# A change to a kernel

A Trainium2 kernel in raw Bass. Each change is traced through the code before it is run; then its result is given, and at the end why.

## The inputs

The reference program's inputs, by name, type and shape:

~~~text
L0_attn_x: float32 [4, 2048, 512]
L0_attn_ln_g: float32 [512]
L0_attn_ln_b: float32 [512]
L0_attn_W_qkv: float32 [512, 1536]
L0_attn_b_qkv: float32 [1536]
L0_attn_W_gate: float32 [512, 512]
L0_attn_b_gate: float32 [512]
L0_attn_W_proj: float32 [512, 512]
L0_attn_b_proj: float32 [512]
L0_ffn_U1: float32 [512, 128]
L0_ffn_V1: float32 [128, 2048]
L0_ffn_b1: float32 [2048]
L0_ffn_U2: float32 [2048, 128]
L0_ffn_V2: float32 [128, 512]
L0_ffn_b2: float32 [512]
~~~

## The kernel

This version passes the check below. Parts that the changes do not touch are left out, as marked.

~~~python
import concourse.bass as bass
from concourse import mybir
from contextlib import ExitStack
F32 = mybir.dt.float32
F32R = mybir.dt.float32r
ALU = mybir.AluOpType
ACT = mybir.ActivationFunctionType
AX = mybir.AxisListType
P = 128
BATCHES = 4
SEQ = 2048
DM = 512
HEAD = 32
DFF = 2048
RANK = 128
KT = DM // P
HPG = P // HEAD
FT = DFF // P
PAIRS = FT // 2
CHUNKS = BATCHES * SEQ // P
POSITIONS = SEQ // P
GROUP = 2 * P
GROUPS = CHUNKS // 2
EPS = 1e-5
NH = DM // HEAD
class Chunk:
    def __init__(self, p, off):
        self.p, self.off = p, off
        self.slot = off % 4
        self.half = off % 2
        m = 4 * p + off if isinstance(p, int) else None
        self.exists = m is None or 0 <= m < CHUNKS
        self.first = m is not None and m < BATCHES
        self.row = (p + off // 4) * P
    def done(self, per=1, i=1):
        return self.p * (4 * per) + (per * self.off + i)
    def dmas(self):
        return self.p * 16 + 16 * (self.off // 4 + 1)
class Group:
    def __init__(self, p, off):
        self.p, self.off = p, off
        g = 2 * p + off if isinstance(p, int) else None
        self.exists = g is None or 0 <= g < GROUPS
    def done(self, per=1, i=1):
        return self.p * (2 * per) + (per * self.off + i)
    def chunk(self, a):
        return Chunk(self.p, 2 * self.off + a)
def wait(eng, sem, value):
    if isinstance(value, int) and value <= 0:
        return
    eng.wait_ge(sem, value)
def steps(eng, step):
    for p in (0, 1):
        for b in range(4):
            step(p, b)
    with eng.Fori(2, POSITIONS - 1) as p:
        for b in range(4):
            step(p, b)
    for p in (POSITIONS - 1, POSITIONS):
        for b in range(4):
            step(p, b)
def block_kernel(nc, x, ln_g, ln_b, w_qkv, b_qkv, w_gate, b_gate, w_proj, b_proj,
                 u1, v1, b1, u2, v2, b2, out, carry_dram):
    ctx = ExitStack()
    with ctx:
        def sb(name, shape, dt=F32):
            return ctx.enter_context(nc.sbuf_tensor(name, shape, dt))
        def sb_over(name, over, shape, dt):
            with nc.sbuf_tensor(name, shape, F32) as first:
                pass
            return first, sb(over, shape, dt)
        def sem(name):
            return ctx.enter_context(nc.semaphore(name))
# ... lines 74 to 79 left out
        GATE, KEY, QUERY, VALUE = range(4)
# ... lines 81 to 117 left out
        h_hi = sb("h_hi", [P, 2, 2 * GROUP], F32R)
        h_full, h_lo = sb_over("h_full", "h_lo", [P, 2, 2 * GROUP], F32R)
        lnb_wide = probs[:, 0, :].rearrange("p (k n) -> p k n", k=KT)
        def bank(name):
            return ctx.enter_context(nc.psum_tensor(name, [P, DM], F32))
        ps_a = bank("ps_a")
        ps_b = bank("ps_b")
        ps_t = bank("ps_t")
        ps_c = bank("ps_c")
        ps_d = bank("ps_d")
        ps_h = [bank("ps_h0"), bank("ps_h1")]
        ps_q = bank("ps_q")
        names = """vectors_turned cols_ready stage_hi stage_lo stage_bias consts_pool state_zero query_zero
# ... lines 131 to 138 left out
            y_done x1_steps x1_small z1_ready x1b_ready tx_done x1t_hi_ready x1t_ready
            p_done pt_hi_ready pt_ready h_done h_full_ready h_hi_ready h_lo_ready
            qacc_done qt_hi_ready qt_ready result_done result_ready carry_in""".split()
        s = {n: sem(n) for n in names}
        x_in = [sem(f"x_in{i}") for i in range(4)]
# ... lines 144 to 147 left out
        wg_v = w_gate.rearrange("(k p) n -> k p n", p=P)
        tiles = [(wg_v[k, :, :], wx_hi[:, k, GATE, :], wx_lo[:, k, GATE, :], None, None) for k in range(KT)]
        for group, third in ((KEY, 1), (QUERY, 0), (VALUE, 2)):
            tiles += [(wq_v[k, :, third * DM:(third + 1) * DM], wx_hi[:, k, group, :],
                       wx_lo[:, k, group, :], k, group) for k in range(KT)]
        wp_v = w_proj.rearrange("(k p) n -> k p n", p=P)
        tiles += [(wp_v[k, :, :], wp_hi[:, k, :], wp_lo[:, k, :], None, None) for k in range(KT)]
        flat = "p k n -> p (k n)"
        tiles.append((u1.rearrange("(k p) n -> p k n", p=P), u1_hi[:, :, :].rearrange(flat),
                      u1_lo[:, :, :].rearrange(flat), None, None))
        for i in range(FT // 4):
            four = slice(4 * i, 4 * i + 4)
            tiles.append((v1[:, i * DM:(i + 1) * DM], v1_hi[:, four, :].rearrange(flat),
                          v1_lo[:, four, :].rearrange(flat), None, None))
        for i in range(FT // 4):
            four = slice(4 * i, 4 * i + 4)
            tiles.append((u2[i * DM:(i + 1) * DM, :].rearrange("(k p) n -> p k n", p=P),
                          u2_hi[:, four, :].rearrange(flat), u2_lo[:, four, :].rearrange(flat), None, None))
        tiles.append((v2, v2_hi[:, :], v2_lo[:, :], None, None))
        FIRST = 4 * KT
        early_tiles = range(FIRST, FIRST + 3)
        late_tiles = [range(FIRST + 3, FIRST + 9), range(FIRST + 9, len(tiles))]
        def stage(t):
            i = t % 6
            return x1s[:, i, :] if i < 4 else h_full[:, i - 4, :]
        with_bias = [t for t, tile in enumerate(tiles) if tile[4] is not None]
        bias_order = [KEY, QUERY, VALUE]
        bias_banks = [ps_c, ps_d, ps_h[0]]
        block = ctx.enter_context(nc.Block())
        @block.sync
        def _(sp):
            def load_x(c):
                if not c.exists:
                    return
                wait(sp, s["x1_steps"], Chunk(c.p, c.off - 4).done(3, 1))
                sp.dma_start(xs[:, c.slot, :], x[c.slot, bass.ds(c.row, P), :]).then_inc(x_in[c.slot], 16)
            def store(c):
                sp.wait_ge(s["result_ready"], c.done())
                sp.dma_start(out[c.slot, bass.ds(c.row, P), :], x1s[:, c.slot, :]).then_inc(stored[c.slot], 16)
            at = 0
# ... lines 188 to 191 left out
            def load_tiles(ts):
                for t in ts:
                    src, slot = tiles[t][0], stage(t)
                    if t >= 6:
                        sp.wait_ge(s["stage_lo"], t - 5)
                        used = sum(w <= t - 6 for w in with_bias)
                        if used:
                            sp.wait_ge(s["stage_bias"], used)
                    dst = slot if len(src.shape) == 2 else slot.rearrange("p (k n) -> p k n", k=src.shape[1])
                    sp.dma_start(dst, src).then_inc(stage_in[t % 6], 16)
            load_x(Chunk(0, 0))
            load_tiles(range(8))
            load_x(Chunk(0, 1))
            load_tiles(range(8, FIRST))
            load_x(Chunk(0, 2))
            load_tiles(range(FIRST, FIRST + 6))
            def step(p, b):
                if isinstance(p, int) and 4 * p + b < 2:
                    load_tiles((range(FIRST + 6, FIRST + 9), range(FIRST + 9, len(tiles)))[b])
                if b % 2:
                    g = Group(p, (b - 5) // 2)
                    for a in range(2):
                        if g.exists:
                            store(g.chunk(a))
                c = Chunk(p, b)
                if c.exists:
                    sp.wait_ge(s["den_steps"], c.done(6, 2))
                    sp.dma_start(carry_dram[c.slot:c.slot + 1, :], key_sums[P - 1:P, :])\
                        .then_inc(carry_out[c.slot], 16)
                after = Chunk(p, b + 1)
                if after.exists and not after.first:
                    sp.wait_ge(carry_out[c.slot], c.dmas())
                    sp.dma_start(key_sums[:, :], carry_dram[after.slot:after.slot + 1, :].broadcast_to([P, DM]))\
                        .then_inc(s["carry_in"], 16)
                load_x(Chunk(p, b + 3))
            steps(sp, step)
            for i in range(4):
                sp.wait_ge(stored[i], 16 * POSITIONS)
                sp.wait_ge(carry_out[i], 16 * POSITIONS)
        @block.gpsimd
        def _(pool):
            E = nc.gpsimd
# ... lines 234 to 247 left out
            def tiny(out_, a, b, op, sem_):
                E.tensor_tensor(out_, a, b, op).then_inc(sem_, 1)
# ... lines 250 to 266 left out
            def add_bias(c):
                if c.exists:
                    pool.wait_ge(s["z_ready"], c.done())
                    E.tensor_tensor(xs[:, c.slot, :], xs[:, c.slot, :], bias_proj[:, :], ALU.add)\
                        .then_inc(s["xb_ready"], 1)
# ... lines 272 to 276 left out
            def h_tail(g, i):
                pool.wait_ge(s["h_hi_ready"], g.done(PAIRS, i + 1))
                E.tensor_tensor(h_lo[:, i % 2, :], h_full[:, i % 2, :], h_hi[:, i % 2, :].bitcast(F32),
                                ALU.subtract).then_inc(s["h_lo_ready"], 1)
            def step(p, b):
                n, c, d = Chunk(p, b), Chunk(p, b - 1), Chunk(p, b - 2)
                ffn = Group(p, (b - 3) // 2) if b % 2 else Group(p, (b - 4) // 2)
                pairs = range(4) if b % 2 else range(4, 8)
                if d.exists:
                    pool.wait_ge(s["z1_ready"], d.done())
                    E.tensor_tensor(x1s[:, d.slot, :], x1s[:, d.slot, :], bias_out[:, :], ALU.add)\
                        .then_inc(s["x1b_ready"], 1)
                if c.exists:
                    if c.first:
                        pool.wait_ge(s["query_zero"], 2)
                    if d.exists:
                        pool.wait_ge(s["x1b_ready"], d.done())
                    if Chunk(p, b + 1).exists:
                        pool.wait_ge(s["x_small"], Chunk(p, b + 1).done(6, 6))
                    elif n.exists:
                        pool.wait_ge(s["x1_small"], d.done(2, 2))
                    for j in range(HPG):
                        rows = slice(HEAD * j, HEAD * (j + 1))
                        pool.wait_ge(s["query_bd_hi_ready"], c.done(HPG, j + 1))
                        if j:
                            pool.wait_ge(s["query_bd_ready"], c.done(HPG, j))
                        E.tensor_tensor(query_bd_lo[rows, :, j, :], query_t[rows, :, :],
                                        query_bd_hi[rows, :, j, :].bitcast(F32), ALU.subtract)\
                            .then_inc(s["query_bd_ready"], 1)
                    pool.wait_ge(s["query_bd_ready"], c.done(HPG, HPG))
                if ffn.exists and b % 2 == 0:
                    h_tail(ffn, pairs[0])
                if n.exists:
                    eps_wide = eps_col[:, :].broadcast_to([P, DM])
                    pool.wait_ge(s["key_steps"], n.done(3, 3))
                    E.tensor_tensor(keys[:, n.half, :], keys[:, n.half, :], eps_wide, ALU.add)\
                        .then_inc(s["key_ready"], 1)
                    pool.wait_ge(s["query_steps"], n.done(3, 3))
                    E.tensor_tensor(queries[:, :], queries[:, :], eps_wide, ALU.add)\
                        .then_inc(s["query_ready"], 1)
                if ffn.exists:
                    if b % 2:
                        h_tail(ffn, pairs[0])
                    h_tail(ffn, pairs[1])
                add_bias(Chunk(p, b + 1))
                if n.exists:
                    pool.wait_ge(s["key_hi_ready"], n.done())
                    E.tensor_tensor(key_lo[:, :], keys[:, n.half, :], key_hi[:, :].bitcast(F32),
                                    ALU.subtract).then_inc(s["key_lo_ready"], 1)
                if ffn.exists:
                    h_tail(ffn, pairs[2])
                    h_tail(ffn, pairs[3])
                if c.exists:
                    pool.wait_ge(s["x1_steps"], c.done(3, 3))
                    wait(pool, s["z1_ready"], d.done())
                    tiny(small1[:, 0:1], moments1[:, 1:2], eps_col[:, :], ALU.add, s["x1_small"])
                    pool.wait_ge(s["x1_small"], c.done(2, 1))
                    tiny(small1[:, 1:2], small1[:, 0:1], minus_half[:, :], ALU.pow, s["x1_small"])
                small_stats(Chunk(p, b + 2))
            steps(pool, step)
        @block.scalar
        def _(act):
            E = nc.scalar
# ... lines 340 to 344 left out
            def z_head(c):
                if c.exists:
                    act.wait_ge(s["tz_done"], c.done())
                    E.activation(zt_hi[:, :, :].rearrange(flat), ps_t[:, :], ACT.Copy)\
                        .then_inc(s["zt_hi_ready"], 1)
            def tile_heads(ts):
                for t in ts:
                    _, hi, _, k, _ = tiles[t]
                    act.wait_ge(stage_in[t % 6], 16 * (t // 6 + 1))
                    scale = 1.0 if k is None else g_cols[:, k:k + 1]
                    E.activation(hi, stage(t), ACT.Copy, scale=scale).then_inc(s["stage_hi"], 1)
# ... lines 356 to 359 left out
            for group, third in ((KEY, 1), (QUERY, 0), (VALUE, 2)):
                act.dma_start(bias[:, group, :], b_row[:, third * DM:(third + 1) * DM].broadcast_to([P, DM]))\
                    .then_inc(s["biases"], 16)
            tile_heads(range(6, FIRST))
            act.dma_start(bias_proj[:, :], b_proj.rearrange("(a n) -> a n", a=1).broadcast_to([P, DM]))\
                .then_inc(s["late_biases"], 16)
            act.dma_start(bias_out[:, :], b2.rearrange("(a n) -> a n", a=1).broadcast_to([P, DM]))\
                .then_inc(s["late_biases"], 16)
            def gelu(g, i):
                act.wait_ge(s["h_done"], g.done(PAIRS, i + 1))
                for a in range(2):
                    last = E.activation(h_full[:, i % 2, a * GROUP:(a + 1) * GROUP],
                                        ps_h[i % 2][:, a * GROUP:(a + 1) * GROUP], ACT.Gelu_apprx_tanh,
                                        bias=b1_cols[:, 2 * i + a:2 * i + a + 1])
                last.then_inc(s["h_full_ready"], 1)
            def step(p, b):
                n, c, d = Chunk(p, b), Chunk(p, b - 1), Chunk(p, b - 2)
                ffn = Group(p, (b - 3) // 2) if b % 2 else Group(p, (b - 4) // 2)
                pairs = range(4) if b % 2 else range(4, 8)
                if c.exists:
                    act.wait_ge(s["tq_done"], c.done())
                    E.activation(query_t.rearrange(flat), ps_t[:, :], ACT.Copy)\
                        .then_inc(s["query_t_ready"], 1)
                if n.exists:
                    act.wait_ge(s["gate_evac"], n.done())
                    E.activation(gate[:, :], gate[:, :], ACT.Sigmoid, accum_out=gate_sum[:, :])\
                        .then_inc(s["gate_sig"], 1)
                if isinstance(p, int) and 4 * p + b == 0:
                    tile_heads(early_tiles)
                if d.exists:
                    act.wait_ge(s["tx_done"], d.done())
                    E.activation(x1t_hi[:, :, d.half * P:(d.half + 1) * P],
                                 ps_t[:, :].rearrange("p (k n) -> p k n", k=KT), ACT.Copy)\
                        .then_inc(s["x1t_hi_ready"], 1)
                if c.exists:
                    if c.first:
                        act.wait_ge(s["query_zero"], 2)
                    act.wait_ge(s["query_t_ready"], c.done())
                    for j in range(HPG):
                        rows = slice(HEAD * j, HEAD * (j + 1))
                        E.activation(query_bd_hi[rows, :, j, :], query_t[rows, :, :], ACT.Copy)\
                            .then_inc(s["query_bd_hi_ready"], 1)
                if c.exists:
                    act.wait_ge(s["tk_done"], c.done())
                    E.activation(key_t_hi[:, :, :].rearrange(flat), ps_t[:, :], ACT.Copy)\
                        .then_inc(s["key_t_hi_ready"], 1)
                if b % 2 and ffn.exists:
                    act.wait_ge(s["p_done"], ffn.done())
                    E.activation(pt_hi[:, :], ps_c[:, 0:GROUP], ACT.Copy).then_inc(s["pt_hi_ready"], 1)
                if ffn.exists and b % 2 == 0:
                    gelu(ffn, pairs[0])
                if ffn.exists and b % 2:
                    gelu(ffn, pairs[0])
                if ffn.exists:
                    gelu(ffn, pairs[1])
                if n.exists:
                    act.wait_ge(s["key_ready"], n.done())
                    if c.exists:
                        act.wait_ge(s["scores_done"], c.done(KT, 2))
                        act.wait_ge(s["query_bd_ready"], c.done(HPG, HPG))
                    E.activation(key_hi[:, :], keys[:, n.half, :], ACT.Copy).then_inc(s["key_hi_ready"], 1)
                if ffn.exists:
                    gelu(ffn, pairs[2])
                if c.exists:
                    act.wait_ge(s["ot_done"], c.done())
                    E.activation(ot_hi[:, :, :].rearrange(flat), ps_b[:, :], ACT.Copy)\
                        .then_inc(s["ot_hi_ready"], 1)
                z_head(Chunk(p, b + 1))
                if ffn.exists:
                    gelu(ffn, pairs[3])
                    if b % 2 == 0:
                        act.wait_ge(s["qacc_done"], ffn.done())
                        E.activation(qt_hi[:, :], ps_q[:, 0:GROUP], ACT.Copy).then_inc(s["qt_hi_ready"], 1)
                if isinstance(p, int) and 4 * p + b < 2:
                    tile_heads(late_tiles[b])
            steps(act, step)
        @block.vector
        def _(dve):
            E = nc.vector
            def x_stats_wait(c):
                if c.exists:
                    dve.wait_ge(x_in[c.slot], c.dmas())
                    wait(dve, s["x_small"], Chunk(c.p, c.off - 4).done(6, 6))
            def x_stats(c):
                if c.exists:
                    E.bn_stats(stats[:, c.slot, :], xs[:, c.slot, :]).then_inc(s["x_stats"], 1)
            def x_moments(c):
                if c.exists:
                    E.bn_aggr(moments[:, c.slot, :], stats[:, c.slot, :]).then_inc(s["x_stats"], 1)
            def x_norm(c):
                if c.exists:
                    dve.wait_ge(s["x_small"], c.done(6, 2))
                    before = Chunk(c.p, c.off - 3)
                    if before.exists:
                        dve.wait_ge(s["tx_done"], before.done())
                    E.tensor_scalar(zs[:, :], xs[:, c.slot, :], moments[:, c.slot, 0:1], small[:, c.slot, 1:2],
                                    ALU.subtract, ALU.mult).then_inc(s["z_ready"], 1)
            for half in (query_bd_hi, query_bd_lo):
                E.memset(half[:, :, :, :].rearrange("p k j n -> p (k j n)").bitcast(F32), 0.0)\
                    .then_inc(s["query_zero"], 1)
            E.memset(state_bd[:, :, :, :].rearrange("p b k n -> p (b k n)"), 0.0).then_inc(s["state_zero"], 1)
            def first_stats(m):
                x_stats_wait(Chunk(0, m))
                x_stats(Chunk(0, m))
                dve.wait_ge(s["x_stats"], 2 * m + 1)
                x_moments(Chunk(0, m))
# ... lines 466 to 468 left out
            def z_tail(c):
                if c.exists:
                    dve.wait_ge(s["zt_hi_ready"], c.done())
                    E.tensor_tensor(zt_lo[:, :, :].rearrange(flat), ps_t[:, :],
                                    zt_hi[:, :, :].rearrange(flat).bitcast(F32), ALU.subtract)\
                        .then_inc(s["zt_ready"], 1)
            def tile_tails(ts):
                for t in ts:
                    _, hi, lo, k, _ = tiles[t]
                    dve.wait_ge(s["stage_hi"], t + 1)
                    if k is None:
                        E.tensor_tensor(lo, stage(t), hi.bitcast(F32), ALU.subtract)\
                            .then_inc(s["stage_lo"], 1)
                    else:
                        E.scalar_tensor_tensor(out=lo, in0=stage(t), scalar=g_cols[:, k:k + 1],
                                               in1=hi.bitcast(F32), op0=ALU.mult, op1=ALU.subtract)\
                            .then_inc(s["stage_lo"], 1)
            tile_tails(range(KT))
            z_tail(Chunk(0, 0))
            tile_tails(range(KT, 10))
            first_stats(1)
            tile_tails(range(10, FIRST))
            dve.wait_ge(s["biases"], 16 * 4)
            for i, group in enumerate(bias_order):
                dve.wait_ge(s["stage_bias"], KT * (i + 1))
                ps = bias_banks[i]
                E.tensor_tensor(bias[:, group, :], ps[:, :], bias[:, group, :], ALU.add)\
                    .then_inc(s["bias_ready"], 1)
            dve.wait_ge(s["bias_ready"], 3)
            def squared_relu(n, done, chain, ps, group, dst, between=lambda: None):
                dve.wait_ge(done, n.done())
                E.scalar_tensor_tensor(out=dst, in0=ps[:, :], scalar=small[:, n.slot, 4:5],
                                       in1=bias[:, group, :], op0=ALU.mult, op1=ALU.add).then_inc(chain, 1)
                dve.wait_ge(chain, n.done(3, 1))
                E.scalar_tensor_tensor(out=dst, in0=dst, scalar=gate_scale[:, 1:2], in1=gate[:, :],
                                       op0=ALU.mult, op1=ALU.mult).then_inc(chain, 1)
                between()
                dve.wait_ge(chain, n.done(3, 2))
                E.scalar_tensor_tensor(out=dst, in0=dst, scalar=0.0, in1=dst, op0=ALU.max, op1=ALU.mult)\
                    .then_inc(chain, 1)
            def h_head(g, i):
                dve.wait_ge(s["h_full_ready"], g.done(PAIRS, i + 1))
                E.tensor_copy(h_hi[:, i % 2, :], h_full[:, i % 2, :]).then_inc(s["h_hi_ready"], 1)
            def step(p, b):
                n, c, d = Chunk(p, b), Chunk(p, b - 1), Chunk(p, b - 2)
                ffn = Group(p, (b - 3) // 2) if b % 2 else Group(p, (b - 4) // 2)
                pairs = range(4) if b % 2 else range(4, 8)
                def x1t_tail():
                    if d.exists:
                        dve.wait_ge(s["x1t_hi_ready"], d.done())
                        part = slice(d.half * P, (d.half + 1) * P)
                        E.tensor_tensor(x1t_lo[:, :, part], ps_t[:, :].rearrange("p (k n) -> p k n", k=KT),
                                        x1t_hi[:, :, part].bitcast(F32), ALU.subtract).then_inc(s["x1t_ready"], 1)
                if n.exists:
                    dve.wait_ge(s["gate_done"], n.done())
                    E.tensor_tensor(gate[:, :], ps_b[:, :], bias[:, GATE, :], ALU.add)\
                        .then_inc(s["gate_evac"], 1)
                    dve.wait_ge(s["gate_sig"], n.done())
                    E.tensor_scalar(gate_scale[:, 0:1], gate_sum[:, :], 1.0 / DM, EPS, ALU.mult, ALU.add)\
                        .then_inc(s["gate_scale_ready"], 1)
# ... lines 529 to 531 left out
                    dve.wait_ge(s["x_small"], n.done(6, 6))
                    squared_relu(n, s["key_done"], s["key_steps"], ps_a, KEY, keys[:, n.half, :],
                                 x1t_tail)
                else:
                    x1t_tail()
                if isinstance(p, int) and 4 * p + b == 0:
                    tile_tails(early_tiles)
                if b % 2:
                    g = Group(p, (b - 5) // 2)
                    for a in range(2):
                        if g.exists:
                            r = g.chunk(a)
                            ps = (ps_d, ps_c)[a]
                            dve.wait_ge(s["result_done"], g.done(2, a + 1))
                            dve.wait_ge(s["x1b_ready"], r.done())
                            E.tensor_tensor(x1s[:, r.slot, :], ps[:, :], x1s[:, r.slot, :], ALU.add)\
                                .then_inc(s["result_ready"], 1)
                if n.exists:
                    if c.exists:
                        dve.wait_ge(s["tq_done"], c.done())
                    squared_relu(n, s["query_done"], s["query_steps"], ps_b, QUERY, queries[:, :])
                x_norm(Chunk(p, b + 1))
                if c.exists:
                    dve.wait_ge(s["key_t_hi_ready"], c.done())
                    E.tensor_tensor(key_t_lo[:, :, :].rearrange(flat), ps_t[:, :],
                                    key_t_hi[:, :, :].rearrange(flat).bitcast(F32), ALU.subtract)\
                        .then_inc(s["key_t_ready"], 1)
                if b % 2 and ffn.exists:
                    dve.wait_ge(s["pt_hi_ready"], ffn.done())
                    E.tensor_tensor(pt_lo[:, :], ps_c[:, 0:GROUP], pt_hi[:, :].bitcast(F32), ALU.subtract)\
                        .then_inc(s["pt_ready"], 1)
                if ffn.exists and b % 2 == 0:
                    h_head(ffn, pairs[0])
                if n.exists:
                    dve.wait_ge(s["value_done"], n.done())
                    E.scalar_tensor_tensor(out=values[:, n.half, :], in0=ps_a[:, :],
                                           scalar=small[:, n.slot, 4:5], in1=bias[:, VALUE, :],
                                           op0=ALU.mult, op1=ALU.add).then_inc(s["value_ready"], 1)
                if ffn.exists and b % 2:
                    h_head(ffn, pairs[0])
                if ffn.exists:
                    h_head(ffn, pairs[1])
                if c.exists:
                    for ft in range(KT):
                        ps = (ps_c, ps_d)[ft % 2]
                        dve.wait_ge(s["scores_done"], c.done(KT, ft + 1))
                        E.tensor_tensor(probs[:, ft % 2, :].rearrange("p (j t) -> p j t", j=HPG),
                                        ps[:, :].rearrange("p (j t) -> p j t", j=HPG),
                                        causal.unsqueeze(1).broadcast_to([P, HPG, P]), ALU.mult)\
                            .then_inc(s["probs_ready"], 1)
                        if ft == 1 and ffn.exists:
                            h_head(ffn, pairs[2])
                    dve.wait_ge(s["state_done"], c.done())
                    for j in range(HPG):
                        q = slice(HEAD * j, HEAD * (j + 1))
                        mine = state_bd[q, c.slot, :, q]
                        new = ps_c[:, :].rearrange("p (k n) -> p k n", k=KT)[q, :, q]
                        last = E.tensor_tensor(mine, new, mine, ALU.add)
                    last.then_inc(s["state_ready"], 1)
                    dve.wait_ge(s["ot_hi_ready"], c.done())
                    E.tensor_tensor(ot_lo[:, :, :].rearrange(flat), ps_b[:, :],
                                    ot_hi[:, :, :].rearrange(flat).bitcast(F32), ALU.subtract)\
                        .then_inc(s["ot_ready"], 1)
                elif ffn.exists:
                    h_head(ffn, pairs[2])
                z_tail(Chunk(p, b + 1))
                if ffn.exists:
                    h_head(ffn, pairs[3])
                if n.exists:
                    den_steps = s["den_steps"]
                    dve.wait_ge(s["sums_done"], n.done())
                    if c.exists:
                        dve.wait_ge(carry_out[c.slot], c.dmas())
                    if n.first:
                        E.tensor_copy(key_sums[:, :], ps_b[:, :]).then_inc(den_steps, 1)
                    else:
                        dve.wait_ge(s["carry_in"], Chunk(n.p, n.off - 4).done(16, 16))
                        E.tensor_tensor(key_sums[:, :], ps_b[:, :], key_sums[:, :], ALU.add).then_inc(den_steps, 1)
                    dve.wait_ge(den_steps, n.done(6, 1))
                    dve.wait_ge(s["query_ready"], n.done())
# ... lines 612 to 642 left out
                if c.exists:
                    dve.wait_ge(s["x1_small"], c.done(2, 2))
                    after = Chunk(p, b + 1)
                    if after.exists:
                        dve.wait_ge(s["tz_done"], after.done())
                    elif d.exists:
                        dve.wait_ge(s["tx_done"], d.done())
                    E.tensor_scalar(zs[:, :], x1s[:, c.slot, :], moments1[:, 0:1], small1[:, 1:2],
                                    ALU.subtract, ALU.mult).then_inc(s["z1_ready"], 1)
                x_moments(ahead)
                if ffn.exists and b % 2 == 0:
                    dve.wait_ge(s["qt_hi_ready"], ffn.done())
                    E.tensor_tensor(qt_lo[:, :], ps_q[:, 0:GROUP], qt_hi[:, :].bitcast(F32), ALU.subtract)\
                        .then_inc(s["qt_ready"], 1)
                if isinstance(p, int) and 4 * p + b < 2:
                    tile_tails(late_tiles[b])
            steps(dve, step)
        @block.tensor
        def _(pe):
            E = nc.tensor
            def product(ps, weights, moving, start=True, stop=True):
                last = len(weights) - 1
                for i, ((wh, wl), (mh, ml)) in enumerate(zip(weights, moving)):
                    E.matmul(ps, wh, mh, start=start and i == 0, stop=False)
                    E.matmul(ps, wh, ml, start=False, stop=False)
                    mm = E.matmul(ps, wl, mh, start=False, stop=stop and i == last)
                return mm
            def transpose4(src, done):
                for k in range(KT):
                    mm = E.transpose(ps_t[:, k * P:(k + 1) * P], src[:, k * P:(k + 1) * P], ident[:, :])
                mm.then_inc(done, 1)
            def project(group, ps, done):
                product(ps[:, :], [(zt_hi[:, k, :], zt_lo[:, k, :]) for k in range(KT)],
                        [(wx_hi[:, k, group, :], wx_lo[:, k, group, :]) for k in range(KT)]).then_inc(done, 1)
            pe.wait_ge(s["vectors"], 48)
# ... lines 678 to 680 left out
            def bias_products(i):
                if i == 0:
                    pe.wait_ge(s["wide"], KT)
                for t in with_bias[KT * i:KT * (i + 1)]:
                    k = tiles[t][3]
                    pe.wait_ge(stage_in[t % 6], 16 * (t // 6 + 1))
                    E.matmul(bias_banks[i][:, :], lnb_wide[:, k, :], stage(t), start=k == 0, stop=k == KT - 1)\
                        .then_inc(s["stage_bias"], 1)
            def tz(c):
                if not c.exists:
                    return
                pe.wait_ge(s["z_ready"], c.done())
                before = Chunk(c.p, c.off - 2)
                if before.exists:
                    pe.wait_ge(s["key_t_ready"], before.done())
                transpose4(zs, s["tz_done"])
            tz(Chunk(0, 0))
            def h_pair(g, i):
                if i == 0:
                    pe.wait_ge(s["pt_ready"], g.done())
                if i >= 2:
                    pe.wait_ge(s["h_full_ready"], g.done(PAIRS, i - 1))
                else:
                    wait(pe, s["h_full_ready"], Group(g.p, g.off - 1).done(PAIRS, PAIRS - 1 + i))
                for a in range(2):
                    j = 2 * i + a
                    mm = product(ps_h[i % 2][:, a * GROUP:(a + 1) * GROUP], [(v1_hi[:, j, :], v1_lo[:, j, :])],
                                 [(pt_hi[:, :], pt_lo[:, :])])
                mm.then_inc(s["h_done"], 1)
            def q_pair(g, i):
                pe.wait_ge(s["h_lo_ready"], g.done(PAIRS, i + 1))
                if i == 0:
                    wait(pe, s["qt_ready"], Group(g.p, g.off - 1).done())
                cols = [slice(a * GROUP, (a + 1) * GROUP) for a in range(2)]
                mm = product(ps_q[:, 0:GROUP], [(u2_hi[:, 2 * i + a, :], u2_lo[:, 2 * i + a, :]) for a in range(2)],
                             [(h_hi[:, i % 2, q], h_lo[:, i % 2, q]) for q in cols],
                             start=i == 0, stop=i == PAIRS - 1)
                if i == PAIRS - 1:
                    mm.then_inc(s["qacc_done"], 1)
            def step(p, b):
                n, c, d = Chunk(p, b), Chunk(p, b - 1), Chunk(p, b - 2)
                ffn = Group(p, (b - 3) // 2) if b % 2 else Group(p, (b - 4) // 2)
                result = Group(p, (b - 5) // 2) if b % 2 else None
                pairs = range(4) if b % 2 else range(4, 8)
                if n.exists:
                    pe.wait_ge(s["zt_ready"], n.done())
# ... lines 727 to 732 left out
                    project(GATE, ps_b, s["gate_done"])
                    if not c.exists:
                        bias_products(2)
                        pe.wait_ge(s["stage_lo"], 2 * KT)
# ... lines 737 to 743 left out
                if n.exists:
                    if d.exists:
                        pe.wait_ge(s["x1_steps"], d.done(3, 1))
                    project(KEY, ps_a, s["key_done"])
                    if not c.exists:
                        pe.wait_ge(s["stage_lo"], FIRST)
                if d.exists:
                    pe.wait_ge(s["z1_ready"], d.done())
                    if c.exists:
                        pe.wait_ge(s["query_t_ready"], c.done())
                    else:
                        pe.wait_ge(s["key_t_ready"], d.done())
                    transpose4(zs, s["tx_done"])
                if result is not None and result.exists:
                    pe.wait_ge(s["qt_ready"], result.done())
                    for a in range(2):
                        cols = slice(a * P, (a + 1) * P)
                        ps = (ps_d, ps_c)[a]
                        before = d if d.exists else Chunk(0, CHUNKS - 1)
                        if a == 0:
                            pe.wait_ge(s["probs_ready"], before.done(KT, KT))
                        else:
                            pe.wait_ge(s["state_ready"], before.done())
                        product(ps[:, :], [(qt_hi[:, cols], qt_lo[:, cols])], [(v2_hi[:, :], v2_lo[:, :])])\
                            .then_inc(s["result_done"], 1)
                if n.exists:
                    pe.wait_ge(s["gate_evac"], n.done())
                    project(QUERY, ps_b, s["query_done"])
                if c.exists:
                    if d.exists:
                        pe.wait_ge(s["x1t_ready"], d.done())
                    else:
                        pe.wait_ge(s["query_t_ready"], c.done())
                    pe.wait_ge(s["key_ready"], c.done())
                    transpose4(keys[:, c.half, :], s["tk_done"])
                if b % 2 and ffn.exists:
                    if isinstance(p, int) and p == 0:
                        pe.wait_ge(s["stage_lo"], len(tiles))
                    pe.wait_ge(s["x1t_ready"], d.done())
                    pe.wait_ge(s["state_ready"], d.done())
                    if result.exists:
                        pe.wait_ge(s["result_ready"], result.chunk(1).done())
                    product(ps_c[:, 0:GROUP], [(u1_hi[:, k, :], u1_lo[:, k, :]) for k in range(KT)],
                            [(x1t_hi[:, k, :], x1t_lo[:, k, :]) for k in range(KT)]).then_inc(s["p_done"], 1)
                if ffn.exists and b % 2 == 0:
                    h_pair(ffn, pairs[0])
                if n.exists:
                    pe.wait_ge(s["key_steps"], n.done(3, 1))
                    project(VALUE, ps_a, s["value_done"])
                if ffn.exists and b % 2:
                    h_pair(ffn, pairs[0])
                if ffn.exists:
                    h_pair(ffn, pairs[1])
                if c.exists:
                    if n.exists:
                        pe.wait_ge(s["query_steps"], n.done(3, 1))
                    else:
                        pe.wait_ge(s["den_steps"], c.done(6, 1))
                    if not c.first:
                        pe.wait_ge(s["state_ready"], Chunk(c.p, c.off - 4).done())
                    def earlier(fts):
                        if not c.first:
                            for ft in fts:
                                E.matmul(ps_b[:, ft * P:(ft + 1) * P], state_bd[:, c.slot, ft, :],
                                         query_t[:, ft, :], start=ft == 0, stop=False, skip_group_check=True)
                    def scores(ft):
                        ps = (ps_c, ps_d)[ft % 2]
                        if ft >= 2:
                            pe.wait_ge(s["probs_ready"], c.done(KT, ft - 1))
                        else:
                            if result is not None and result.exists:
                                pe.wait_ge(s["result_ready"], result.chunk(1 - ft).done())
                            if b % 2 and ffn.exists and ft == 0:
                                pe.wait_ge(s["pt_ready"], ffn.done())
                            if d.exists:
                                if ft == 0:
                                    pe.wait_ge(s["state_ready"], d.done())
                                else:
                                    pe.wait_ge(s["probs_ready"], d.done(KT, KT))
                        product(ps[:, :], [(key_t_hi[:, ft, :], key_t_lo[:, ft, :])],
                                [(query_bd_hi[:, ft, :, :].rearrange("p j t -> p (j t)"),
                                  query_bd_lo[:, ft, :, :].rearrange("p j t -> p (j t)"))])\
                            .then_inc(s["scores_done"], 1)
                    def mix(ft):
                        pe.wait_ge(s["probs_ready"], c.done(KT, ft + 1))
                        for j in range(HPG):
                            h = ft * HPG + j
                            mm = E.matmul(ps_b[HEAD * j:HEAD * (j + 1), ft * P:(ft + 1) * P],
                                          values[:, c.half, h * HEAD:(h + 1) * HEAD],
                                          probs[:, ft % 2, j * P:(j + 1) * P],
                                          start=c.first and ft == 0, stop=True,
                                          tile_position=(0, HEAD * j), skip_group_check=True)
                        return mm
                    earlier((0, 1))
                    pe.wait_ge(s["query_bd_ready"], c.done(HPG, HPG))
# ... lines 839 to 844 left out
                if ffn.exists:
                    q_pair(ffn, pairs[0])
                    h_pair(ffn, pairs[2])
                if c.exists:
                    scores(2)
                    mix(1)
                if ffn.exists:
                    q_pair(ffn, pairs[1])
                if c.exists:
                    scores(3)
                    mix(2)
                    pe.wait_ge(s["probs_ready"], c.done(KT, 3))
                    for ft in range(KT):
                        cols = slice(ft * P, (ft + 1) * P)
                        mm = E.matmul(ps_c[:, cols], keys[:, c.half, cols], values[:, c.half, cols],
# ... lines 860 to 873 left out
                if c.exists:
                    if c.first:
                        pe.wait_ge(s["stage_lo"], FIRST + KT)
                    pe.wait_ge(s["ot_ready"], c.done())
                    if n.exists:
# ... lines 879 to 886 left out
_INS = ['L0_attn_x', 'L0_attn_ln_g', 'L0_attn_ln_b', 'L0_attn_W_qkv', 'L0_attn_b_qkv', 'L0_attn_W_gate',
        'L0_attn_b_gate', 'L0_attn_W_proj', 'L0_attn_b_proj', 'L0_ffn_U1', 'L0_ffn_V1', 'L0_ffn_b1',
        'L0_ffn_U2', 'L0_ffn_V2', 'L0_ffn_b2']
def kernel(**inputs):
# ... lines 891 to 896 left out
    for name in _INS:
        a = _np.ascontiguousarray(inputs[name])
        arrays[name] = a
        args.append(nc.dram_tensor(name, a.shape, _mybir.dt.from_np(a.dtype), kind="ExternalInput").ap())
    out = nc.dram_tensor("out", (BATCHES, SEQ, DM), _mybir.dt.float32, kind="ExternalOutput").ap()
    carry_dram = nc.dram_tensor("carry_rows", (BATCHES, DM), _mybir.dt.float32, kind="Internal").ap()
# ... lines 903 to 906 left out
~~~

## The check

Each version is built for the chip and then run in the instruction-level simulator with its race detector on. The run must end, and the outputs must be finite and agree with the reference within bounds. A version can fail by a data race, a semaphore race, a deadlock, NaN or inf, wrong values, a read of memory that it has not written, or a refusal by the build. The simulator fills memory that was never written with NaN and refuses most reads of bytes that still belong to an earlier tile.

## Change 1, to the kernel above

~~~diff
--- before.py
+++ after.py
@@ -49,6 +49,8 @@
     if isinstance(value, int) and value <= 0:
         return
     eng.wait_ge(sem, value)
+def is_last(p):
+    return isinstance(p, int) and p == POSITIONS
 def steps(eng, step):
     for p in (0, 1):
         for b in range(4):
@@ -166,7 +168,7 @@
         tiles.append((v2, v2_hi[:, :], v2_lo[:, :], None, None))
         FIRST = 4 * KT
         early_tiles = range(FIRST, FIRST + 3)
-        late_tiles = [range(FIRST + 3, FIRST + 9), range(FIRST + 9, len(tiles))]
+        late_tiles = [range(FIRST + 3, FIRST + 9), range(FIRST + 9, FIRST + 12), range(FIRST + 12, len(tiles))]
         def stage(t):
             i = t % 6
             return x1s[:, i, :] if i < 4 else h_full[:, i - 4, :]
@@ -304,7 +306,7 @@
                                         query_bd_hi[rows, :, j, :].bitcast(F32), ALU.subtract)\
                             .then_inc(s["query_bd_ready"], 1)
                     pool.wait_ge(s["query_bd_ready"], c.done(HPG, HPG))
-                if ffn.exists and b % 2 == 0:
+                if ffn.exists and b % 2 == 0 and not is_last(p):
                     h_tail(ffn, pairs[0])
                 if n.exists:
                     eps_wide = eps_col[:, :].broadcast_to([P, DM])
@@ -314,7 +316,7 @@
                     pool.wait_ge(s["query_steps"], n.done(3, 3))
                     E.tensor_tensor(queries[:, :], queries[:, :], eps_wide, ALU.add)\
                         .then_inc(s["query_ready"], 1)
-                if ffn.exists:
+                if ffn.exists and not is_last(p):
                     if b % 2:
                         h_tail(ffn, pairs[0])
                     h_tail(ffn, pairs[1])
@@ -323,7 +325,7 @@
                     pool.wait_ge(s["key_hi_ready"], n.done())
                     E.tensor_tensor(key_lo[:, :], keys[:, n.half, :], key_hi[:, :].bitcast(F32),
                                     ALU.subtract).then_inc(s["key_lo_ready"], 1)
-                if ffn.exists:
+                if ffn.exists and not is_last(p):
                     h_tail(ffn, pairs[2])
                     h_tail(ffn, pairs[3])
                 if c.exists:
@@ -430,7 +432,7 @@
                     if b % 2 == 0:
                         act.wait_ge(s["qacc_done"], ffn.done())
                         E.activation(qt_hi[:, :], ps_q[:, 0:GROUP], ACT.Copy).then_inc(s["qt_hi_ready"], 1)
-                if isinstance(p, int) and 4 * p + b < 2:
+                if isinstance(p, int) and 4 * p + b < 3:
                     tile_heads(late_tiles[b])
             steps(act, step)
         @block.vector
@@ -506,13 +508,19 @@
                 dve.wait_ge(chain, n.done(3, 2))
                 E.scalar_tensor_tensor(out=dst, in0=dst, scalar=0.0, in1=dst, op0=ALU.max, op1=ALU.mult)\
                     .then_inc(chain, 1)
-            def h_head(g, i):
+            def h_head(g, i, tail=False):
                 dve.wait_ge(s["h_full_ready"], g.done(PAIRS, i + 1))
                 E.tensor_copy(h_hi[:, i % 2, :], h_full[:, i % 2, :]).then_inc(s["h_hi_ready"], 1)
+                if tail:
+                    dve.wait_ge(s["h_hi_ready"], g.done(PAIRS, i + 1))
+                    dve.wait_ge(s["h_lo_ready"], g.done(PAIRS, i))
+                    E.tensor_tensor(h_lo[:, i % 2, :], h_full[:, i % 2, :], h_hi[:, i % 2, :].bitcast(F32),
+                                    ALU.subtract).then_inc(s["h_lo_ready"], 1)
             def step(p, b):
                 n, c, d = Chunk(p, b), Chunk(p, b - 1), Chunk(p, b - 2)
                 ffn = Group(p, (b - 3) // 2) if b % 2 else Group(p, (b - 4) // 2)
                 pairs = range(4) if b % 2 else range(4, 8)
+                finishing = is_last(p)
                 def x1t_tail():
                     if d.exists:
                         dve.wait_ge(s["x1t_hi_ready"], d.done())
@@ -541,7 +549,7 @@
                     for a in range(2):
                         if g.exists:
                             r = g.chunk(a)
-                            ps = (ps_d, ps_c)[a]
+                            ps = (ps_c, ps_d)[a]
                             dve.wait_ge(s["result_done"], g.done(2, a + 1))
                             dve.wait_ge(s["x1b_ready"], r.done())
                             E.tensor_tensor(x1s[:, r.slot, :], ps[:, :], x1s[:, r.slot, :], ALU.add)\
@@ -561,16 +569,16 @@
                     E.tensor_tensor(pt_lo[:, :], ps_c[:, 0:GROUP], pt_hi[:, :].bitcast(F32), ALU.subtract)\
                         .then_inc(s["pt_ready"], 1)
                 if ffn.exists and b % 2 == 0:
-                    h_head(ffn, pairs[0])
+                    h_head(ffn, pairs[0], finishing)
                 if n.exists:
                     dve.wait_ge(s["value_done"], n.done())
                     E.scalar_tensor_tensor(out=values[:, n.half, :], in0=ps_a[:, :],
                                            scalar=small[:, n.slot, 4:5], in1=bias[:, VALUE, :],
                                            op0=ALU.mult, op1=ALU.add).then_inc(s["value_ready"], 1)
                 if ffn.exists and b % 2:
-                    h_head(ffn, pairs[0])
+                    h_head(ffn, pairs[0], finishing)
                 if ffn.exists:
-                    h_head(ffn, pairs[1])
+                    h_head(ffn, pairs[1], finishing)
                 if c.exists:
                     for ft in range(KT):
                         ps = (ps_c, ps_d)[ft % 2]
@@ -580,7 +588,7 @@
                                         causal.unsqueeze(1).broadcast_to([P, HPG, P]), ALU.mult)\
                             .then_inc(s["probs_ready"], 1)
                         if ft == 1 and ffn.exists:
-                            h_head(ffn, pairs[2])
+                            h_head(ffn, pairs[2], finishing)
                     dve.wait_ge(s["state_done"], c.done())
                     for j in range(HPG):
                         q = slice(HEAD * j, HEAD * (j + 1))
@@ -593,10 +601,10 @@
                                     ot_hi[:, :, :].rearrange(flat).bitcast(F32), ALU.subtract)\
                         .then_inc(s["ot_ready"], 1)
                 elif ffn.exists:
-                    h_head(ffn, pairs[2])
+                    h_head(ffn, pairs[2], finishing)
                 z_tail(Chunk(p, b + 1))
                 if ffn.exists:
-                    h_head(ffn, pairs[3])
+                    h_head(ffn, pairs[3], finishing)
                 if n.exists:
                     den_steps = s["den_steps"]
                     dve.wait_ge(s["sums_done"], n.done())
@@ -654,7 +662,7 @@
                     dve.wait_ge(s["qt_hi_ready"], ffn.done())
                     E.tensor_tensor(qt_lo[:, :], ps_q[:, 0:GROUP], qt_hi[:, :].bitcast(F32), ALU.subtract)\
                         .then_inc(s["qt_ready"], 1)
-                if isinstance(p, int) and 4 * p + b < 2:
+                if isinstance(p, int) and 4 * p + b < 3:
                     tile_tails(late_tiles[b])
             steps(dve, step)
         @block.tensor
@@ -758,9 +766,9 @@
                     pe.wait_ge(s["qt_ready"], result.done())
                     for a in range(2):
                         cols = slice(a * P, (a + 1) * P)
-                        ps = (ps_d, ps_c)[a]
+                        ps = (ps_c, ps_d)[a]
                         before = d if d.exists else Chunk(0, CHUNKS - 1)
-                        if a == 0:
+                        if a:
                             pe.wait_ge(s["probs_ready"], before.done(KT, KT))
                         else:
                             pe.wait_ge(s["state_ready"], before.done())
@@ -782,7 +790,7 @@
                     pe.wait_ge(s["x1t_ready"], d.done())
                     pe.wait_ge(s["state_ready"], d.done())
                     if result.exists:
-                        pe.wait_ge(s["result_ready"], result.chunk(1).done())
+                        pe.wait_ge(s["result_ready"], result.chunk(0).done())
                     product(ps_c[:, 0:GROUP], [(u1_hi[:, k, :], u1_lo[:, k, :]) for k in range(KT)],
                             [(x1t_hi[:, k, :], x1t_lo[:, k, :]) for k in range(KT)]).then_inc(s["p_done"], 1)
                 if ffn.exists and b % 2 == 0:
@@ -812,7 +820,7 @@
                             pe.wait_ge(s["probs_ready"], c.done(KT, ft - 1))
                         else:
                             if result is not None and result.exists:
-                                pe.wait_ge(s["result_ready"], result.chunk(1 - ft).done())
+                                pe.wait_ge(s["result_ready"], result.chunk(ft).done())
                             if b % 2 and ffn.exists and ft == 0:
                                 pe.wait_ge(s["pt_ready"], ffn.done())
                             if d.exists:
~~~

### Trace

1. The diff, in order:
- `is_last(p)` is added, true only for integer p = 16.
- `late_tiles` goes from two ranges to three.
- Pool skips all three `h_tail` places when `is_last(p)`.
- ACT `tile_heads` and DVE `tile_tails` take late tiles for `4 * p + b < 3`.
- `h_head` gains `tail`, which writes `h_lo` and increments `h_lo_ready` on DVE. Four call places pass `finishing`.
- The result banks swap in DVE and PE, from `(ps_d, ps_c)` to `(ps_c, ps_d)`. The `probs_ready`/`state_ready` test is inverted.
- The `result_ready` waits before the `p_done` product and in `scores` name other chunks.

2. Tile numbers. FIRST = 16; wp is 16..19, u1 20, v1 21..24, u2 25..28, v2 29, so the length is 30. Early is 16..18. Late is 19..24, 25..27 and 28..29: every tile once, in order, so `stage_hi >= t + 1` and the `stage_lo` counts still match. SP still loads 22..24 at step 0 and 25..29 at step 1. Tile 29 waits `stage_lo >= 24`, and DVE reaches 25 at the end of step 0, so SP does not need the new third batch.

3. Do tiles stay too long in a stage slot? Tiles 28 and 29 use 28 % 6 = 4 and 5, which are `h_full[:, 0]` and `h_full[:, 1]`. Tiles 25..27 use x1s slots 1..3 and are consumed at step 1 as before, ahead of chunk 1 at step 2. The first gelu write to `h_full` belongs to Group 0 at step 3. It waits `h_done`, whose product follows PE's `pe.wait_ge(s["stage_lo"], len(tiles))`, value 30. DVE gives 30 at the end of step 2, after each tail has waited for its head. Both readers have finished by then.

4. Does that wait of 30 form a cycle? PE meets it at step 3. DVE's step 2 needs PE's step 2 work and DMAs already issued, besides work of ACT and Pool, but nothing of PE's step 3. The wp wait, `FIRST + KT` = 20 for chunk 0 at step 1, is met by tile 19 at the end of step 0. No cycle appears in the printed lines.

5. The last trips. At p = 16, b = 0: c = 63, ffn = Group 30, pairs 4..7. At b = 1: Group 31, pairs 0..3. At b = 2: Group 31, pairs 4..7. At b = 3: Group 32 does not exist. Pool skips these twelve tails and DVE makes twelve. All four `h_head` places carry the flag, and pairs[2] is reached by `ft == 1` at b = 0 and by the `elif` at b = 1 and 2.

6. `h_lo_ready` now has two incrementing engines. Pool's last is Group 30 pair 3, count 244. DVE's first tail waits `g.done(PAIRS, 4)` = 256 - 16 + 4 = 244 before making 245. Group 31 pair 0 waits 248 and makes 249; the final count is 256. PE's `g.done(PAIRS, i + 1)` values can therefore be met by one increment order only. The two-source suspicion ends at `dve.wait_ge(s["h_lo_ready"], g.done(PAIRS, i))`.

7. Could DVE wait on itself or on a blocked Pool? Pool's tails for pairs 2 and 3 of Group 30 lie in step 63. They need `h_hi_ready` from DVE's step 63, plus key and query work from step 63 of DVE and ACT. None needs DVE's step 64. At step 64 DVE makes tails 4 and 5 before the scores loop. PE's `q_pair(4)` then precedes `h_pair(6)`, whose gelu feeds the DVE call after ft = 1. PE's `scores(1)` needs nothing from DVE past that call. The chain advances.

8. Data of the DVE tail. `h_lo` lies over `h_full` by `sb_over`, the same shape and index, so the subtract is in place, as Pool's was. The Trainium skill's DVE page says the pipeline DRAIN does not make a same-engine read-after-write safe. The `h_hi` read is guarded by `dve.wait_ge(s["h_hi_ready"], g.done(PAIRS, i + 1))`, which also finishes the copy's read of `h_full`. The next gelu on that half waits `h_done`. For pair i + 2, the printed order puts `h_pair(2)` after `q_pair(0)`. The place of `h_pair` for pairs[3] is left out and unchanged. Both inputs start at partition 0 in SBUF, so the operands are legal.

9. What did Pool lose? Its waits on `h_hi_ready` at steps 64..66. Its remaining work is query_bd_lo of chunk 63 (before the first removed tail), the tiny ops, and x1s adds. The tiny ops wait `x1_steps` and `z1_ready`; the add for chunk 63 waits `z1_ready`. The last ordering they need comes from those named waits. `small_stats` is left out, but its chunks do not exist there.

10. Banks. The score loop uses ft 1, 3 on ps_d; state uses ps_c. Result a = 0 now writes ps_c after `state_ready`, and a = 1 writes ps_d after all four `probs_ready`. Both sides use `(ps_c, ps_d)`, so data goes to the right x1s slot. The `p_done` product writes ps_c after `result.chunk(0).done()`, which is the ps_c evacuation. `scores(0)` on ps_c waits chunk(0); `scores(1)` on ps_d waits chunk(1). For Group 0 at p = 1, b = 1 (off = -2) those values are 4 - 4 + 1 = 1 and 2. In the Fori the same expressions hold.

11. Is the weaker wait missed where no `scores` follows? At p = 16, b = 1, DVE reads ps_d for Group 30's second chunk, count 62, and PE waits only for 61. PE's next write of ps_d is Group 31's a = 1 at b = 3. It follows `pe.wait_ge(s["qt_ready"], result.done())` = 32, incremented by DVE's `qt_lo` at b = 2, later than that read. The skill calls the VectorE queue strict FIFO, the next op starting only when the pipe empties; the later increment thus covers the read. The four state adds with only `last.then_inc` use the same order. ps_c at b = 3 is covered too, because `h_pair` 0 waited `pt_ready` after both readers.

12. Between those steps, with chunk 61's ps_c evacuated, PE may write ps_c while DVE reads ps_d. These are different banks, so no collision arises.

13. Weighing. No fault was found. The riskiest new access is DVE's write of `h_lo` with the hand-over from Pool, closed by the wait at 244. Next is ps_d at p = 16, b = 3, closed by `qt_ready`. Residual doubt lies in the left-out PE lines. The forecast is a pass.

Verdict before the run: it passes the check (chance of passing: 89 in 100).

### Result

The version passed the check.

## Why change 1 passed

A near version failed with a data race:

~~~text
RaceCondition: Single-core race (core 0)
READ(h_full) without proper synchronization with prior op WRITE(h_lo) which is Pool instruction #85, but this READ is only synchronized with Pool instructions through #84.
Prior Instruction I-514 :  PL TensorTensor wait:S[h_hi_ready]>=4 out=[dt.float32r@h_lo_set+512:[[1024, 128], [1, 512]]] in=[dt.float32@h_full_set+512:[[1024, 128], [1, 512]], dt.float32@h_hi_set+512:[[1024, 128], [1, 512]]] op=AluOpType.subtract  update:S[h_lo_ready]++1
[cut]
~~~

From that version to this one:

~~~diff
--- before.py
+++ after.py
@@ -521,5 +521,5 @@
                 ffn = Group(p, (b - 3) // 2) if b % 2 else Group(p, (b - 4) // 2)
                 pairs = range(4) if b % 2 else range(4, 8)
-                last = is_last(p)
+                finishing = is_last(p)
                 def x1t_tail():
                     if d.exists:
@@ -570,5 +570,5 @@
                         .then_inc(s["pt_ready"], 1)
                 if ffn.exists and b % 2 == 0:
-                    h_head(ffn, pairs[0], last)
+                    h_head(ffn, pairs[0], finishing)
                 if n.exists:
                     dve.wait_ge(s["value_done"], n.done())
@@ -577,7 +577,7 @@
                                            op0=ALU.mult, op1=ALU.add).then_inc(s["value_ready"], 1)
                 if ffn.exists and b % 2:
-                    h_head(ffn, pairs[0], last)
+                    h_head(ffn, pairs[0], finishing)
                 if ffn.exists:
-                    h_head(ffn, pairs[1], last)
+                    h_head(ffn, pairs[1], finishing)
                 if c.exists:
                     for ft in range(KT):
@@ -589,5 +589,5 @@
                             .then_inc(s["probs_ready"], 1)
                         if ft == 1 and ffn.exists:
-                            h_head(ffn, pairs[2], last)
+                            h_head(ffn, pairs[2], finishing)
                     dve.wait_ge(s["state_done"], c.done())
                     for j in range(HPG):
@@ -602,8 +602,8 @@
                         .then_inc(s["ot_ready"], 1)
                 elif ffn.exists:
-                    h_head(ffn, pairs[2], last)
+                    h_head(ffn, pairs[2], finishing)
                 z_tail(Chunk(p, b + 1))
                 if ffn.exists:
-                    h_head(ffn, pairs[3], last)
+                    h_head(ffn, pairs[3], finishing)
                 if n.exists:
                     den_steps = s["den_steps"]
~~~

The split of the tails holds only if DVE makes them exactly where Pool skips them. The flag could most easily have broken. `step` already binds a local in its `if c.exists:` block, `last = E.tensor_tensor(mine, new, mine, ALU.add)`, before `h_head(ffn, pairs[3], ...)`. The line `finishing = is_last(p)` uses a name that no printed line of `step` rebinds, so the sixth call still gets False for p below 16.

The near version named the flag `last`. At step 3 (p = 0, b = 3, c = chunk 2) the pairs[3] call received an instruction object, which is likely truthy. DVE then made a tail for Group 0 pair 3 that Pool made too.

The message fits. I-514 waits `S[h_hi_ready]>=4` and works at offset +512, which is pair 3, half 1. DVE's own wait, `g.done(PAIRS, i)` = 3, covers Pool only through its third tail, #84. I-514 is #85, the fourth. `h_lo` lies over `h_full`, so the DVE read met an unordered write of the same bytes.

The rule comes from Python scoping in the code plus the message. In p = 16 Pool skips, and the waits 244 and up keep the hand-over in one order.

The trace in hindsight. The forecast was right. Step 6 closes the hand-over: 244, then 245, final 256. No step asked whether the flag keeps its value up to the sixth call, although step 11 quotes `last.then_inc`.

False steps:
- Step 1, "Four call places pass `finishing`": there are six.
- Step 5, "All four `h_head` places": six calls serve four pairs.
- Step 12, "chunk 61's ps_c evacuated": the count is 61, the chunk is 60.
- Step 11, "the next op starting only when the pipe empties": the VectorE page adds that a next op that is not held starts earlier.

Steps 8 and 9 touch left-out lines (`h_pair` for pairs[3], `small_stats`). The pass settles those doubts for the checker only; the chip was not run.

To carry over. When a change passes a new local flag to calls spread through a long step function, look for every other assignment to that name between its definition and the last call, and work out the flag's value at each call on an ordinary trip as well as the last.
